# First version of a pre-LayerNorm graph-attention layer: a two-mask fp16 matmul path with a runtime-selected fp32 row-softmax fallback, in raw Bass with hand-written semaphores

A Trainium2 kernel in raw Bass, reviewed for correctness before it was run.

## The reference

~~~python
import numpy as np
import jax
import jax.numpy as jnp
def _softmax(x, axis=-1):
    return jax.nn.softmax(x, axis=axis)
def _gelu(x):
    return jax.nn.gelu(x, approximate=True)
def _silu(x):
    return jax.nn.silu(x)
def _sigmoid(x):
    return jax.nn.sigmoid(x)
def _layernorm(x, axis=-1, eps=1e-5):
    m = jnp.mean(x, axis=axis, keepdims=True)
    v = jnp.var(x, axis=axis, keepdims=True)
    return (x - m) / jnp.sqrt(v + eps)
def _scatter_add(tgt, idx, src, axis=0):
    return tgt.at[idx].add(src)
def _segment_sum(src, seg, n):
    return jax.ops.segment_sum(src, seg, n)
kernel_name = 'mk_adj_preln_d1_adj_64_45dae1'
def setup_inputs(seed: int = 0):
    np.random.seed(seed)
    _w = jnp.asarray
    def _rec_inputs():
        import jax
        import jax.numpy as jnp
        _gk = jax.random.key(seed)
        x = -9.806e-05 + 1 * jax.random.normal(jax.random.fold_in(_gk, 1), (8192, 64), jnp.float32)
        _w = (1.0 + jnp.arange(8192, dtype=jnp.float32)) ** -0.5
        _w = _w / _w.mean()
        _pij = jnp.clip(0.000488281 * _w[:, None] * _w[None, :], 0.0, 1.0)
        _a = jax.random.uniform(jax.random.fold_in(_gk, 2), (8192, 8192)) < _pij
        adj = _a.astype(jnp.int32)
        return x, adj
    x, adj = _rec_inputs()
    def _L0_gnn_setup():
        import jax, jax.numpy as jnp
        import numpy as np
        ALPHA = 0.2
        NEG_BIG = jnp.float32(-9000000000000000.0)
        key = jax.random.key(seed)
        k1, k2, k3, k4 = jax.random.split(key, 4)
        N, F_IN, F_OUT = (8192, 64, 64)
        inputs = jax.random.normal(k1, (N, F_IN), dtype=jnp.float32)
        adj = jax.random.randint(k2, (N, N), 0, 2, dtype=jnp.int32)
        gain = 1.414
        lim_w = gain * np.sqrt(6.0 / (F_IN + F_OUT))
        W = jax.random.uniform(k3, (F_IN, F_OUT), dtype=jnp.float32, minval=-lim_w, maxval=lim_w)
        lim_a = gain * np.sqrt(6.0 / (2 * F_OUT + 1))
        a = jax.random.uniform(k4, (2 * F_OUT, 1), dtype=jnp.float32, minval=-lim_a, maxval=lim_a)
        return {'inputs': inputs, 'adj': adj, 'W': W, 'a': a}
    _L0_gnn_all = _L0_gnn_setup()
    _L0_gnn_in = {k: v for k, v in _L0_gnn_all.items() if k in ('W', 'a', )}
    del _L0_gnn_all
    return {
        "x": x,
        "adj": adj,
        "L0_gnn_W": _L0_gnn_in["W"],
        "L0_gnn_a": _L0_gnn_in["a"],
    }
def reference(x, adj, L0_gnn_W, L0_gnn_a):
    import jax
    import jax.numpy as jnp
    def _L0_gnn_ref(inputs, adj, W, a):
        import jax, jax.numpy as jnp
        import numpy as np
        ALPHA = 0.2
        NEG_BIG = jnp.float32(-9000000000000000.0)
        Wh = inputs @ W
        F_out = W.shape[1]
        a_src = a[:F_out, 0]
        a_dst = a[F_out:, 0]
        e = (Wh @ a_src)[:, None] + (Wh @ a_dst)[None, :]
        e = jnp.where(e > 0, e, ALPHA * e)
        scores = jnp.where(adj > 0, e, NEG_BIG)
        attention = jax.nn.softmax(scores, axis=1)
        h_prime = attention @ Wh
        return jax.nn.elu(h_prime)
    h = jnp.maximum(_layernorm(x, axis=-1), 0.0)
    x = x + _L0_gnn_ref(h, adj, L0_gnn_W, L0_gnn_a)
    return x
_drawn_inputs = setup_inputs
def setup_inputs(seed=0):
    import zlib
    import numpy as np
    out = dict(_drawn_inputs(seed))
    spreads = {}
    factors = {}
    for name, (base, spread) in spreads.items():
        noise = np.random.default_rng([zlib.crc32(name.encode()), seed]).standard_normal(out[name].shape)
        drawn = base * np.exp(spread * noise) if base else spread * noise
        out[name] = jnp.asarray(drawn.astype(out[name].dtype))
    for name, factor in factors.items():
        out[name] = (out[name] * factor).astype(out[name].dtype)
    return out
~~~

## The kernel

A first version; none has passed the check yet.

The kernel normalises x, projects it, and replaces the 8192×8192 softmax by two masked matmuls, since the exponential of a leaky ReLU factors into a row term and a column term on each side of zero. Adjacency tiles become ±1 in fp16, are transposed on TensorE, and are compared with s > −d to give a positive and a negative mask. The masks multiply hi/lo fp16 features and denominators, so the sums keep nearly fp32 accuracy. If the spread of d or the size of W is outside the safe range, every engine takes a plain fp32 softmax path instead.

~~~python
import concourse.bass as bass
from concourse import mybir
from contextlib import ExitStack
def gat_preln_program(nc, x, adj, w, a, out):
    fp32 = mybir.dt.float32
    fp16 = mybir.dt.float16
    i32 = mybir.dt.int32
    ALU = mybir.AluOpType
    ACT = mybir.ActivationFunctionType
    AX = mybir.AxisListType
    MAX = bass.bass_isa.ReduceOp.max
    ADD = bass.bass_isa.ReduceOp.add
    P = 128
    N, F = x.shape
    T = N // P
    HALVES = P // F
    Q = T // HALVES
    ALPHA = 0.2
    EPS = 1e-5
    SPAN = 8.5
    LO = 2048.0
    VTOP = 32000.0
    DTOP = 16384.0
    OFF = -1.0e38
    IB = 1024
    NB = N // IB
    RT = IB // P
    JC = 512
    JP = 256
    JT = JP // P
    NS = N // JP
    SLOTS = 4
    SPL = JC // JP
    CYC = SLOTS * SPL
    W = JT * IB
    WA = 1280
    DW = 32
    GW = 3
    ROUNDS = [range(r, min(r + GW, RT)) for r in range(0, RT, GW)]
    OW = 2 * F + 2
    x_t = x.rearrange("(t p) f -> p t f", p=P)
    out_t = out.rearrange("(t p) f -> p t f", p=P)
    adj_t = adj.rearrange("(t p) j -> p t j", p=P)
    ctx = ExitStack()
    with ctx:
        def sb(name, shape, dt=fp32):
            return ctx.enter_context(nc.sbuf_tensor(name, shape, dt))
        def sem(name):
            return ctx.enter_context(nc.semaphore(name))
        ring = sb("ring", [P, SLOTS * RT * JC], i32)
        slots = ring[:, :].rearrange("p (s t j) -> p s t j", s=SLOTS, t=RT)
        gen_adj = ring[:, 0:N]
        s_rows = sb("s_rows", [P, N])
        d_rows = s_rows
        feat = sb("feat", [P, 2 * T * P], fp16)
        feats = feat[:, :].rearrange("p (k t c) -> p k t c", k=2, t=T)
        gen_p = feat[:, :].bitcast(fp32)
        den_w = sb("den_w", [P, 2, T, 2], fp16)
        den_pad = sb("den_pad", [P, 2, 2, JT, DW], fp16)
        mask = sb("mask", [P, 2, RT, JP], fp16)
        big = sb("big", [P, 13 * 1024])
        hT = big[:, 0:4096]
        wh = big[:, 4096:8192].rearrange("p (t f) -> p t f", t=T)
        xa = big[:, 8192:12288].rearrange("p (t f) -> p t f", t=T)
        scr = hT.rearrange("p (t f) -> p t f", t=T)
        fscaled = xa
        gen_pT = big[:, 8192:8192 + 2 * 512]
        gen_x = big[:, 10240:10240 + F]
        gen_o = big[:, 10304:10304 + F]
        gen_e = big[:, 10368:10368 + F]
        big16 = big[:, :].bitcast(fp16)
        code = big16[:, 0:2 * W].rearrange("p (b w) -> p b w", b=2)
        m_pos = big16[:, 2 * W:4 * W].rearrange("p (b w) -> p b w", b=2)
        m_neg = big16[:, 4 * W:6 * W].rearrange("p (b w) -> p b w", b=2)
        fast0 = 3 * W
        acc_sb = big[:, fast0:fast0 + 2 * IB].rearrange("p (k i) -> p k i", k=2)
        den_sb = big[:, fast0 + 2 * IB:fast0 + 2 * IB + 512]
        at = fast0 + 2 * IB + 512
        num = big[:, at:at + RT * F].rearrange("p (t f) -> p t f", t=RT)
        num2 = big[:, at + 512:at + 1024].rearrange("p (t f) -> p t f", t=RT)
        elu = big[:, at + 1024:at + 1536].rearrange("p (t f) -> p t f", t=RT)
        res = big[:, at + 1536:at + 2048].rearrange("p (t f) -> p t f", t=RT)
        w2 = sb("w2", [P, F])
        a2 = sb("a2", [F, 2])
        wT = sb("wT", [F, P])
        wa = sb("wa", [P, 2])
        wa_src = sb("wa_src", [P, P])
        wa_dst = sb("wa_dst", [P, P])
        ident = sb("ident", [P, P])
        ident16 = sb("ident16", [P, P], fp16)
        join = sb("join", [P, F])
        den_join = sb("den_join", [P, 2, 2])
        ones_n = sb("ones_n", [P, P])
        mean_wh = sb("mean_wh", [P, F])
        stat = sb("stat", [P, 6, T])
        sd = sb("sd", [P, 2, T])
        neg_d = sb("neg_d", [P, T])
        ext = sb("ext", [P, 4])
        allx = sb("allx", [P, 4])
        sc = sb("sc", [P, 12])
        flag = sb("flag", [P, 1], i32)
        e_pos = sb("e_pos", [P, T])
        e_neg = sb("e_neg", [P, T])
        scaled = sb("scaled", [P, T])
        row_pos = sb("row_pos", [P, T])
        row_neg = sb("row_neg", [P, T])
        dd = sb("dd", [P, 4, RT])
        g1 = sb("g1", [P, 8])
        minus_half = sc[:, 11:12]
        w_sq = stat[:, 4, 0:F]
        res_dummy = g1[:, 7:8]
        bank = [ctx.enter_context(nc.psum_tensor(f"bank{k}", [P, 512], fp32)) for k in range(8)]
        tr = [bank[k][:, :].bitcast(fp16) for k in (0, 1)]
        acc = [[bank[2], bank[3]], [bank[4], bank[5]]]
        den = bank[6]
        end = bank[7]
        x_in, w_in = sem("x_in"), sem("w_in")
        adj_in = [sem(f"adj_in{k}") for k in range(SLOTS)]
        adj_used = sem("adj_used")
        mask_used = sem("mask_used")
        coded = sem("coded")
        neg_act = sem("neg_act")
        masks_dve = sem("masks_dve")
        masks_free = sem("masks_free")
        pad_ready = sem("pad_ready")
        acc_act, acc_dve = sem("acc_act"), sem("acc_dve")
        round_pe, round_dve = sem("round_pe"), sem("round_dve")
        elu_in, elu_out = sem("elu_in"), sem("elu_out")
        res_in, res_done, stored = sem("res_in"), sem("res_done"), sem("stored")
        dve, pe_s, act_s, pool_s = sem("dve"), sem("pe_s"), sem("act_s"), sem("pool_s")
        pool_waits = sem("pool_waits")
        consts, sums, xn_ready, relu_done = sem("consts"), sem("sums"), sem("xn_ready"), sem("relu_done")
        sq_done, rt_done, centered = sem("sq_done"), sem("rt_done"), sem("centered")
        xT_done = sem("xT_done")
        wT_done, wTc, wa_done, wac = sem("wT_done"), sem("wTc"), sem("wa_done"), sem("wac")
        wh_pe, wh_copied, sd_pe, sd_copied = sem("wh_pe"), sem("wh_copied"), sem("sd_pe"), sem("sd_copied")
        sr_pe, sr_copied = sem("sr_pe"), sem("sr_copied")
        ext_ready, ext_all, scal, exps = sem("ext_ready"), sem("ext_all"), sem("scal"), sem("exps")
        fsc_ready, fhi_ready, fts = sem("fsc_ready"), sem("fhi_ready"), sem("fts")
        rows_ready, mean_pe, flag_ready = sem("rows_ready"), sem("mean_pe"), sem("flag_ready")
        g_in, g_x, g_dr_pe, g_dr = sem("g_in"), sem("g_x"), sem("g_dr_pe"), sem("g_dr")
        g_score, g_exp, g_tr, g_trc = sem("g_score"), sem("g_exp"), sem("g_tr"), sem("g_trc")
        g_pv, g_read, g_n, g_e, g_o, g_st = (sem("g_pv"), sem("g_read"), sem("g_n"), sem("g_e"),
                                             sem("g_o"), sem("g_st"))
        def is_fast(eng):
            eng.wait_ge(flag_ready, 1)
            return eng.value_load(flag[0:1, 0:1], min_val=0, max_val=1)
        block = ctx.enter_context(nc.Block())
        @block.sync
        def _(sp):
            sp.dma_start(w2[0:F, :], w).then_inc(w_in, 16)
            sp.dma_start(w2[F:P, :], w).then_inc(w_in, 16)
            for k in range(2):
                sp.dma_start(a2[:, k:k + 1], a[k * F:(k + 1) * F, :]).then_inc(w_in, 16)
            sp.dma_start(xa, x_t).then_inc(x_in, 16)
            def load(b, c, slot):
                sp.dma_start(slots[:, slot], adj_t[:, bass.ds(b * RT, RT), bass.ds(c * JC, JC)])\
                    .then_inc(adj_in[slot], 16)
            for k in range(SLOTS):
                load(0, k, k)
            fast = is_fast(sp)
            with sp.If(fast == 1):
                def turn(b, m, first):
                    for k in range(SLOTS):
                        sp.wait_ge(adj_used, (b * NS + m * CYC) - CYC + (k + 1) * SPL)
                        load(b, m * SLOTS + k, k)
                with sp.Fori(1, NS // CYC) as m:
                    turn(0, m, True)
                with sp.Fori(1, NB) as b:
                    with sp.Fori(0, NS // CYC) as m:
                        turn(b, m, False)
            with sp.If(fast == 0):
                for k in range(SLOTS):
                    sp.wait_ge(adj_in[k], 16)
                with sp.Fori(0, T) as t:
                    sp.wait_ge(g_score, t + 1)
                    sp.dma_start(gen_adj, adj[bass.ds(t * P, P), :]).then_inc(g_in, 16)
                    sp.wait_ge(g_o, t + 1)
                    sp.dma_start(gen_x, x[bass.ds(t * P, P), :]).then_inc(g_x, 16)
        @block.gpsimd
        def _(pool):
            def held():
                pool.sem_inc(pool_waits, 1)
            nc.gpsimd.memset(ident[:, :], 0.0).then_inc(pool_s, 1)
            nc.gpsimd.memset(join[:, :], 0.0).then_inc(pool_s, 1)
            nc.gpsimd.memset(den_join[:, :, :], 0.0).then_inc(pool_s, 1)
            nc.gpsimd.memset(ones_n[:, :], 1.0 / N).then_inc(pool_s, 1)
            nc.gpsimd.memset(den_pad[:, :, :, :, :], 0.0).then_inc(pool_s, 1)
            pool.wait_ge(pool_s, 5)
            def put(ap, value, base, pattern):
                return nc.gpsimd.affine_select(out=ap, in_=ap, compare_op=ALU.not_equal, fill=value,
                                               base=base, pattern=pattern, channel_multiplier=1)
            put(ident[:, :], 1.0, 0, [[-1, P]]).then_inc(pool_s, 1)
            put(join[:, :], 1.0, 0, [[-1, F]]).then_inc(pool_s, 1)
            pool.wait_ge(pool_s, 7)
            nc.gpsimd.tensor_copy(ident16[:, :], ident[:, :]).then_inc(pool_s, 1)
            put(join[:, :], 1.0 / LO, -F, [[-1, F]]).then_inc(pool_s, 1)
            put(den_join[:, :, :], 1.0, 0, [[-DW, 2], [-2 * DW, 2]]).then_inc(pool_s, 1)
            pool.wait_ge(pool_s, 10)
            put(den_join[:, :, :], 1.0 / LO, -1, [[-DW, 2], [-2 * DW, 2]]).then_inc(consts, 1)
            pool.wait_ge(ext_ready, 1)
            nc.gpsimd.partition_all_reduce(allx[:, 0:2], ext[:, 0:2], P, MAX).then_inc(ext_all, 1)
            nc.gpsimd.partition_all_reduce(allx[:, 2:3], ext[:, 2:3], P, ADD).then_inc(ext_all, 1)
            fast = is_fast(pool)
            with pool.If(fast == 1):
                pool.wait_ge(fts, 2)
                def pad(g, sj, buf):
                    pool.wait_ge(masks_free, g + 1)
                    held()
                    nc.gpsimd.tensor_copy(den_pad[:, buf, :, :, 0:2],
                                          den_w[:, :, bass.ds(sj * JT, JT), :]).then_inc(pad_ready, 1)
                with pool.Fori(0, NB) as b:
                    pool.wait_ge(res_done, b + 1)
                    held()
                    pool.dma_start(res, x_t[:, bass.ds(b * RT, RT), :]).then_inc(res_in, 16)
                    with pool.Fori(0, NS // 2) as m:
                        pad(b * NS + m * 2, m * 2, 0)
                        pad(b * NS + m * 2 + 1, m * 2 + 1, 1)
                    pool.wait_ge(res_done, b + 2)
                    held()
                    pool.dma_start(out_t[:, bass.ds(b * RT, RT), :], num).then_inc(stored, 16)
                    pool.wait_ge(stored, b * 16 + 16)
            with pool.If(fast == 0):
                with pool.Fori(0, T) as t:
                    pool.wait_ge(g_o, t + 2)
                    held()
                    pool.dma_start(out[bass.ds(t * P, P), :], gen_o).then_inc(g_st, 16)
                    pool.wait_ge(g_st, t * 16 + 16)
        @block.scalar
        def _(act):
            act.wait_ge(centered, 1)
            nc.scalar.activation(scr, xa, ACT.Square).then_inc(sq_done, 1)
            act.wait_ge(sums, 2)
            nc.scalar.activation(stat[:, 2, :], stat[:, 1, :], ACT.Sqrt).then_inc(rt_done, 1)
            for g in range(Q // 4):
                act.wait_ge(xT_done, g + 1)
                nc.scalar.activation(hT[:, bass.ts(g, 512)], bank[g % 2][:, :], ACT.Relu)\
                    .then_inc(relu_done, 1)
            s_view = s_rows[:, :].rearrange("p (q h c) -> p q h c", h=HALVES, c=P)
            for g in range(Q // 4 * HALVES):
                act.wait_ge(sr_pe, g + 1)
                nc.scalar.activation(s_view[:, 4 * (g // 2):4 * (g // 2) + 4, g % 2, :],
                                     bank[g % 2][:, :].rearrange("p (q c) -> p q c", q=4), ACT.Copy)\
                    .then_inc(sr_copied, 1)
            act.wait_ge(mean_pe, 1)
            nc.scalar.activation(mean_wh[:, :], end[:, 0:F], ACT.Copy).then_inc(act_s, 1)
            fast = is_fast(act)
            with act.If(fast == 1):
                act.wait_ge(scal, 1)
                nc.scalar.activation(e_pos[:, :], sd[:, 1, :], ACT.Exp, bias=sc[:, 0:1]).then_inc(exps, 1)
                nc.scalar.activation(e_neg[:, :], sd[:, 1, :], ACT.Exp, bias=sc[:, 1:2], scale=ALPHA)\
                    .then_inc(exps, 1)
                act.wait_ge(rows_ready, 1)
                nc.scalar.activation(row_pos[:, :], stat[:, 4, :], ACT.Exp, scale=1 - ALPHA)\
                    .then_inc(exps, 1)
                nc.scalar.activation(row_neg[:, :], stat[:, 5, :], ACT.Exp, scale=ALPHA - 1)\
                    .then_inc(exps, 1)
                for k in range(2):
                    act.wait_ge(fsc_ready, k + 1)
                    nc.scalar.activation(feats[:, k, :, 0:F], fscaled, ACT.Copy, scale=1 / LO)\
                        .then_inc(fhi_ready, 1)
                def convert(g, r, first):
                    slot, part = r // SPL, r % SPL
                    if first:
                        act.wait_ge(adj_in[slot], 16)
                    else:
                        act.wait_ge(adj_in[slot], (g - r) // CYC * 16 + 16)
                        act.wait_ge(mask_used, (g - 1) * JT)
                    nc.scalar.activation(mask[:, r % 2], slots[:, slot, :, bass.ts(part, JP)],
                                         ACT.Sign, bias=minus_half).then_inc(adj_used, 1)
                def negatives(g, buf):
                    act.wait_ge(coded, (g + 1) * JT)
                    act.wait_ge(masks_free, g + 1)
                    nc.scalar.activation(m_neg[:, buf, 0:WA], code[:, buf, 0:WA], ACT.Relu, scale=-1.0)\
                        .then_inc(neg_act, 1)
                LEAD = 2
                for r in range(LEAD):
                    convert(r, r, True)
                def turn(b, m, last):
                    for r in range(CYC):
                        g = b * NS + m * CYC + r
                        if not (last and r + LEAD >= CYC):
                            rr = (r + LEAD) % CYC
                            turn_no = b * (NS // CYC) + m + (r + LEAD) // CYC
                            slot, part = rr // SPL, rr % SPL
                            act.wait_ge(adj_in[slot], turn_no * 16 + 16)
                            act.wait_ge(mask_used, (g + 1) * JT)
                            nc.scalar.activation(mask[:, rr % 2], slots[:, slot, :, bass.ts(part, JP)],
                                                 ACT.Sign, bias=minus_half).then_inc(adj_used, 1)
                        negatives(g, r % 2)
                def finish(b):
                    act.wait_ge(masks_free, (b + 1) * NS + 2)
                    act.wait_ge(round_pe, b * len(ROUNDS))
                    for h in range(2):
                        nc.scalar.activation(acc_sb[:, 0, bass.ts(h, 512)], acc[0][h][:, :], ACT.Copy)\
                            .then_inc(acc_act, 1)
                    act.wait_ge(elu_in, b + 1)
                    nc.scalar.activation(elu, elu, ACT.Exp).then_inc(elu_out, 1)
                with act.Fori(0, NB - 1) as b:
                    with act.Fori(0, NS // CYC) as m:
                        turn(b, m, False)
                    finish(b)
                with act.Fori(0, NS // CYC - 1) as m:
                    turn(NB - 1, m, False)
                turn(NB - 1, NS // CYC - 1, True)
                finish(NB - 1)
            with act.If(fast == 0):
                with act.Fori(0, T) as t:
                    act.wait_ge(g_score, t + 2)
                    nc.scalar.activation(gen_p, gen_p, ACT.Exp, bias=g1[:, 1:2], accum_out=g1[:, 2:3])\
                        .then_inc(g_exp, 1)
                    act.wait_ge(g_n, t + 1)
                    nc.scalar.activation(gen_e, gen_e, ACT.Exp).then_inc(g_e, 1)
        @block.vector
        def _(v):
            chain = [0]
            def link(ins):
                chain[0] += 1
                ins.then_inc(dve, 1)
                v.wait_ge(dve, chain[0])
            def over_f(ap):
                return ap.unsqueeze(2).to_broadcast([P, T, F])
            nc.vector.memset(minus_half, -0.5).then_inc(consts, 1)
            v.wait_ge(wT_done, 1)
            nc.vector.tensor_copy(wT[:, 0:F], end[0:F, 0:F]).then_inc(wTc, 1)
            nc.vector.tensor_copy(wT[:, F:P], end[0:F, 0:F]).then_inc(wTc, 1)
            v.wait_ge(wa_done, 1)
            link(nc.vector.tensor_copy(wa[:, :], bank[6][:, 0:2]))
            nc.vector.tensor_copy(wa_src[:, :], wa[:, 0:1].to_broadcast([P, P])).then_inc(wac, 1)
            nc.vector.tensor_copy(wa_dst[:, :], wa[:, 1:2].to_broadcast([P, P])).then_inc(wac, 1)
            v.wait_ge(x_in, 16)
            link(nc.vector.tensor_reduce(stat[:, 0, :], xa, AX.X, ALU.add))
            link(nc.vector.tensor_scalar(stat[:, 0, :], stat[:, 0, :], 1.0 / F, None, ALU.mult))
            nc.vector.tensor_tensor(xa, xa, over_f(stat[:, 0, :]), ALU.subtract).then_inc(centered, 1)
            v.wait_ge(sq_done, 1)
            nc.vector.tensor_reduce(stat[:, 0, :], scr, AX.X, ALU.add).then_inc(sums, 1)
            v.wait_ge(sums, 1)
            nc.vector.tensor_scalar(stat[:, 1, :], stat[:, 0, :], 1.0 / F, EPS, ALU.mult, ALU.add)\
                .then_inc(sums, 1)
            v.wait_ge(sums, 2)
            v.wait_ge(rt_done, 1)
            link(nc.vector.reciprocal(stat[:, 3, :], stat[:, 2, :]))
            link(nc.vector.tensor_tensor(stat[:, 4, :], stat[:, 3, :], stat[:, 3, :], ALU.mult))
            link(nc.vector.tensor_tensor(stat[:, 4, :], stat[:, 4, :], stat[:, 1, :], ALU.mult))
            link(nc.vector.tensor_scalar(stat[:, 4, :], stat[:, 4, :], -0.5, 1.5, ALU.mult, ALU.add))
            link(nc.vector.tensor_tensor(stat[:, 3, :], stat[:, 3, :], stat[:, 4, :], ALU.mult))
            nc.vector.tensor_tensor(xa, xa, over_f(stat[:, 3, :]), ALU.mult).then_inc(xn_ready, 1)
            v.wait_ge(sd_pe, 1)
            sdv = sd[:, :, :].rearrange("p k (q h) -> p q h k", h=HALVES)
            for h in range(HALVES):
                link(nc.vector.tensor_copy(sdv[:, :, h, :],
                                           bank[4 + h][:, 0:2 * Q].rearrange("p (q k) -> p q k", k=2)))
            link(nc.vector.tensor_scalar(neg_d[:, :], sd[:, 1, :], -1.0, None, ALU.mult))
            link(nc.vector.tensor_reduce(ext[:, 0:1], sd[:, 1, :], AX.X, ALU.max))
            link(nc.vector.tensor_reduce(ext[:, 1:2], neg_d[:, :], AX.X, ALU.max))
            v.wait_ge(w_in, 64)
            link(nc.vector.tensor_tensor(w_sq, w2[:, :], w2[:, :], ALU.mult))
            nc.vector.tensor_reduce(ext[:, 2:3], w_sq, AX.X, ALU.add).then_inc(ext_ready, 1)
            whv = big[:, 4096:8192].rearrange("p (q h f) -> p q h f", h=HALVES, f=F)
            for g in range(Q // 8):
                for h in range(HALVES):
                    n = g * HALVES + h
                    v.wait_ge(wh_pe, n + 1)
                    nc.vector.tensor_copy(whv[:, 8 * g:8 * g + 8, h, :],
                                          bank[2 + h][:, :].rearrange("p (q f) -> p q f", q=8))\
                        .then_inc(wh_copied, 1)
            v.wait_ge(wh_copied, Q // 8 * HALVES)
            v.wait_ge(ext_all, 2)
            link(nc.vector.tensor_tensor(sc[:, 2:3], allx[:, 0:1], allx[:, 1:2], ALU.add))
            link(nc.vector.tensor_scalar(sc[:, 3:4], sc[:, 2:3], SPAN, None, ALU.is_le))
            link(nc.vector.tensor_scalar(sc[:, 4:5], allx[:, 2:3], 1e-20, None, ALU.is_ge))
            link(nc.vector.tensor_tensor(sc[:, 3:4], sc[:, 3:4], sc[:, 4:5], ALU.mult))
            link(nc.vector.tensor_scalar(sc[:, 4:5], allx[:, 2:3], 1e20, None, ALU.is_le))
            nc.vector.tensor_tensor(flag[:, :], sc[:, 3:4], sc[:, 4:5], ALU.mult).then_inc(flag_ready, 1)
            chained = chain[0]
            fast = is_fast(v)
            with v.If(fast == 1):
                link(nc.vector.tensor_scalar(sc[:, 0:1], allx[:, 0:1], -1.0, None, ALU.mult))
                nc.vector.tensor_scalar(sc[:, 1:2], allx[:, 0:1], -ALPHA, None, ALU.mult)\
                    .then_inc(scal, 1)
                link(nc.vector.tensor_scalar(sc[:, 5:6], allx[:, 2:3], 0.25 * float(F) ** 0.5,
                                             0.5 * float(F) ** 0.5, ALU.mult, ALU.add))
                link(nc.vector.reciprocal(sc[:, 6:7], sc[:, 5:6]))
                link(nc.vector.tensor_scalar(stat[:, 4, :], sd[:, 0, :], allx[:, 0:1], 0.0,
                                             ALU.add, ALU.min))
                nc.vector.tensor_scalar(stat[:, 5, :], sd[:, 0, :], allx[:, 0:1], 0.0,
                                        ALU.add, ALU.max).then_inc(rows_ready, 1)
                for k, e in enumerate((e_pos, e_neg)):
                    v.wait_ge(exps, k + 1)
                    link(nc.vector.tensor_scalar(den_w[:, k, :, 0], e[:, :], DTOP, None, ALU.mult))
                    link(nc.vector.tensor_scalar(scaled[:, :], e[:, :], DTOP * LO, None, ALU.mult))
                    link(nc.vector.scalar_tensor_tensor(den_w[:, k, :, 1], den_w[:, k, :, 0], -LO,
                                                        scaled[:, :], ALU.mult, ALU.add))
                    link(nc.vector.tensor_scalar(scaled[:, :], e[:, :], sc[:, 6:7], VTOP * LO,
                                                 ALU.mult, ALU.mult))
                    nc.vector.tensor_tensor(fscaled, wh, over_f(scaled[:, :]), ALU.mult)\
                        .then_inc(fsc_ready, 1)
                    v.wait_ge(fhi_ready, k + 1)
                    nc.vector.scalar_tensor_tensor(feats[:, k, :, F:P], feats[:, k, :, 0:F], -LO,
                                                   fscaled, ALU.mult, ALU.add).then_inc(fts, 1)
                    v.wait_ge(fts, k + 1)
                v.wait_ge(act_s, 1)
                v.wait_ge(exps, 4)
                v.wait_ge(sr_copied, Q // 4 * HALVES)
                nc.vector.memset(res_dummy, 0.0).then_inc(res_done, 1)
                def step(b, sj, buf):
                    g = b * NS + sj
                    v.wait_ge(neg_act, g + 1)
                    for u in range(JT):
                        v.wait_ge(mask_used, g * JT + u + 1)
                        nc.vector.scalar_tensor_tensor(
                            code[:, buf, bass.ts(u, IB)], s_rows[:, bass.ds(b * IB, IB)],
                            neg_d[:, bass.ds(sj * JT + u, 1)], tr[u][:, :], ALU.is_gt, ALU.subtract)\
                            .then_inc(coded, 1)
                    v.wait_ge(masks_free, g + 1)
                    v.wait_ge(coded, (g + 1) * JT)
                    nc.vector.tensor_scalar(m_pos[:, buf, :], code[:, buf, :], 0.0, None, ALU.is_equal)
                    nc.vector.tensor_scalar(m_neg[:, buf, WA:W], code[:, buf, WA:W], -1.0, None,
                                            ALU.is_equal).then_inc(masks_dve, 1)
                def lk(ins, val):
                    ins.then_inc(dve, 1)
                    v.wait_ge(dve, val)
                with v.Fori(0, NB) as b:
                    with v.Fori(0, NS // 2) as m:
                        step(b, m * 2, 0)
                        step(b, m * 2 + 1, 1)
                    v.wait_ge(masks_free, (b + 1) * NS + 2)
                    for h in range(2):
                        nc.vector.tensor_copy(acc_sb[:, 1, bass.ts(h, 512)], acc[1][h][:, :])\
                            .then_inc(acc_dve, 1)
                    nc.vector.tensor_copy(den_sb, den[:, :]).then_inc(acc_dve, 1)
                    v.wait_ge(stored, b * 16)
                    per = 2 * len(ROUNDS) + 5
                    c = chain[0]
                    step_no = 0
                    for r, tiles in enumerate(ROUNDS):
                        n = len(tiles)
                        v.wait_ge(round_pe, b * len(ROUNDS) + r + 1)
                        ends = end[:, 0:n * OW].rearrange("p (t c) -> p t c", c=OW)
                        pos = row_pos[:, bass.ds(b * RT + tiles[0], n)]
                        neg = row_neg[:, bass.ds(b * RT + tiles[0], n)]
                        t0, t1 = tiles[0], tiles[0] + n
                        nc.vector.tensor_tensor(num[:, t0:t1, :], ends[:, :, 0:F],
                                                pos.unsqueeze(2).to_broadcast([P, n, F]), ALU.mult)
                        nc.vector.tensor_tensor(num2[:, t0:t1, :], ends[:, :, F:2 * F],
                                                neg.unsqueeze(2).to_broadcast([P, n, F]), ALU.mult)
                        nc.vector.tensor_tensor(dd[:, 0, t0:t1], ends[:, :, 2 * F], pos, ALU.mult)
                        nc.vector.tensor_tensor(dd[:, 1, t0:t1], ends[:, :, 2 * F + 1], neg, ALU.mult)\
                            .then_inc(round_dve, 1)
                    v.wait_ge(round_dve, b * len(ROUNDS) + len(ROUNDS))
                    CH = 8
                    def tie(ins, k):
                        ins.then_inc(dve, 1)
                        v.wait_ge(dve, b * CH + c + k)
                    def wide(ap):
                        return ap.unsqueeze(2).to_broadcast([P, RT, F])
                    nc.vector.tensor_tensor(num, num, num2, ALU.add)
                    tie(nc.vector.tensor_tensor(dd[:, 0, :], dd[:, 0, :], dd[:, 1, :], ALU.add), 1)
                    tie(nc.vector.tensor_scalar(dd[:, 2, :], dd[:, 0, :], 0.0, None, ALU.is_equal), 2)
                    tie(nc.vector.tensor_tensor(dd[:, 0, :], dd[:, 0, :], dd[:, 2, :], ALU.add), 3)
                    tie(nc.vector.reciprocal(dd[:, 3, :], dd[:, 0, :]), 4)
                    tie(nc.vector.tensor_scalar(dd[:, 3, :], dd[:, 3, :], sc[:, 5:6], DTOP / VTOP,
                                                ALU.mult, ALU.mult), 5)
                    nc.vector.tensor_tensor(num, num, wide(dd[:, 3, :]), ALU.mult)
                    tie(nc.vector.tensor_tensor(num2, mean_wh[:, :].unsqueeze(1).to_broadcast([P, RT, F]),
                                                wide(dd[:, 2, :]), ALU.mult), 6)
                    tie(nc.vector.tensor_tensor(num, num, num2, ALU.add), 7)
                    nc.vector.tensor_scalar(elu, num, 0.0, None, ALU.min).then_inc(elu_in, 1)
                    v.wait_ge(res_in, b * 16 + 16)
                    tie(nc.vector.scalar_tensor_tensor(num, num, 0.0, res, ALU.max, ALU.add), 8)
                    v.wait_ge(elu_out, b + 1)
                    nc.vector.scalar_tensor_tensor(num, elu, -1.0, num, ALU.add, ALU.add)\
                        .then_inc(res_done, 1)
            with v.If(fast == 0):
                v.wait_ge(act_s, 1)
                v.wait_ge(sr_copied, Q // 4 * HALVES)
                d_view = d_rows[:, :].rearrange("p (q h c) -> p q h c", h=HALVES, c=P)
                for g in range(Q // 4 * HALVES):
                    v.wait_ge(g_dr_pe, g + 1)
                    nc.vector.tensor_copy(d_view[:, 4 * (g // 2):4 * (g // 2) + 4, g % 2, :],
                                          bank[g % 2][:, :].rearrange("p (q c) -> p q c", q=4))\
                        .then_inc(g_dr, 1)
                v.wait_ge(g_dr, Q // 4 * HALVES)
                nc.vector.memset(gen_e, 0.0).then_inc(g_score, 1)
                v.wait_ge(g_score, 1)
                nc.vector.memset(gen_o, 0.0).then_inc(g_o, 1)
                v.wait_ge(g_o, 1)
                GCH = 12
                with v.Fori(0, T) as t:
                    def tie(ins, k):
                        ins.then_inc(dve, 1)
                        v.wait_ge(dve, chained + t * GCH + k)
                    v.wait_ge(g_in, t * 16 + 16)
                    v.wait_ge(g_pv, t)
                    tie(nc.vector.tensor_scalar(gen_p, gen_adj, 0.0, OFF, ALU.is_le, ALU.mult), 1)
                    tie(nc.vector.tensor_tensor(gen_p, gen_p, d_rows[:, :], ALU.add), 2)
                    tie(nc.vector.tensor_reduce(g1[:, 0:1], gen_p, AX.X, ALU.max), 3)
                    s_col = sd[:, 0, bass.ds(t, 1)]
                    tie(nc.vector.tensor_scalar(gen_p, gen_p, s_col, None, ALU.add), 4)
                    tie(nc.vector.tensor_scalar(g1[:, 0:1], g1[:, 0:1], s_col, None, ALU.add), 5)
                    tie(nc.vector.scalar_tensor_tensor(g1[:, 3:4], g1[:, 0:1], ALPHA, g1[:, 0:1],
                                                       ALU.mult, ALU.max), 6)
                    tie(nc.vector.tensor_scalar(g1[:, 1:2], g1[:, 3:4], -1.0, None, ALU.mult), 7)
                    nc.vector.scalar_tensor_tensor(gen_p, gen_p, ALPHA, gen_p, ALU.mult, ALU.max)\
                        .then_inc(g_score, 1)
                    for c in range(T // 4):
                        v.wait_ge(g_tr, t * (T // 4) + c + 1)
                        nc.vector.tensor_copy(gen_pT[:, bass.ts(c % 2, 512)], bank[c % 2][:, :])\
                            .then_inc(g_trc, 1)
                    v.wait_ge(g_pv, t + 1)
                    v.wait_ge(g_exp, t + 1)
                    tie(nc.vector.reciprocal(g1[:, 4:5], g1[:, 2:3]), 8)
                    v.wait_ge(g_st, t * 16)
                    tie(nc.vector.tensor_scalar(gen_o, bank[2][:, 0:F], g1[:, 4:5], None, ALU.mult), 9)
                    nc.vector.tensor_scalar(gen_e, gen_o, 0.0, None, ALU.min).then_inc(g_n, 1)
                    v.wait_ge(g_x, t * 16 + 16)
                    tie(nc.vector.scalar_tensor_tensor(gen_o, gen_o, 0.0, gen_x, ALU.max, ALU.add), 10)
                    v.wait_ge(g_e, t + 1)
                    tie(nc.vector.tensor_scalar(gen_e, gen_e, -1.0, None, ALU.add), 11)
                    tie(nc.vector.tensor_tensor(gen_o, gen_e, gen_o, ALU.add), 12)
                    nc.vector.tensor_copy(g1[:, 5:6], g1[:, 4:5]).then_inc(g_o, 1)
        @block.tensor
        def _(pe):
            pe.wait_ge(consts, 2)
            pe.wait_ge(w_in, 64)
            nc.tensor.transpose(end[0:F, 0:F], w2[0:F, :], ident[0:F, 0:F]).then_inc(wT_done, 1)
            pe.wait_ge(wTc, 2)
            nc.tensor.matmul(bank[6][:, 0:2], wT[:, :], a2[:, :], start=True, stop=True)\
                .then_inc(wa_done, 1)
            pe.wait_ge(xn_ready, 1)
            for g in range(Q // 4):
                if g >= 2:
                    pe.wait_ge(relu_done, g - 1)
                for u in range(4):
                    q = 4 * g + u
                    last = nc.tensor.transpose(bank[g % 2][:, bass.ts(u, P)],
                                               xa[:, 2 * q:2 * q + 2, :].rearrange("p t f -> p (t f)"),
                                               ident[:, :])
                last.then_inc(xT_done, 1)
            pe.wait_ge(wac, 2)
            pe.wait_ge(relu_done, Q // 4)
            for q in range(Q):
                for h in range(HALVES):
                    hp = slice(h * F, (h + 1) * F)
                    last = nc.tensor.matmul(bank[4 + h][:, 2 * q:2 * q + 2], hT[hp, bass.ts(q, P)],
                                            wa[hp, :], start=True, stop=True)
            last.then_inc(sd_pe, 1)
            for g in range(Q // 8):
                for h in range(HALVES):
                    n = g * HALVES + h
                    hp = slice(h * F, (h + 1) * F)
                    if g:
                        pe.wait_ge(wh_copied, n - 1)
                    for u in range(8):
                        q = 8 * g + u
                        last = nc.tensor.matmul(bank[2 + h][:, bass.ts(u, F)], hT[hp, bass.ts(q, P)],
                                                w2[hp, :], start=True, stop=True)
                    last.then_inc(wh_pe, 1)
            for g in range(Q // 4 * HALVES):
                h = g % 2
                hp = slice(h * F, (h + 1) * F)
                if g >= 2:
                    pe.wait_ge(sr_copied, g - 1)
                nc.tensor.matmul(bank[h][:, :], wa_src[hp, :], hT[hp, bass.ts(g // 2, 512)],
                                 start=True, stop=True).then_inc(sr_pe, 1)
            pe.wait_ge(wh_copied, Q // 8 * HALVES)
            for t in range(T):
                last = nc.tensor.matmul(end[:, 0:F], ones_n[:, :], wh[:, t, :],
                                        start=(t == 0), stop=(t == T - 1))
            last.then_inc(mean_pe, 1)
            fast = is_fast(pe)
            with pe.If(fast == 1):
                pe.wait_ge(fts, 2)
                pe.wait_ge(act_s, 1)
                pe.wait_ge(sr_copied, Q // 4 * HALVES)
                nc.tensor.transpose(tr[0][:, 0:P], ident16[:, :], ident16[:, :]).then_inc(neg_act, 2)
                nc.tensor.transpose(tr[0][:, 0:P], ident16[:, :], ident16[:, :]).then_inc(masks_free, 2)
                def transposes(g, buf, first):
                    pe.wait_ge(adj_used, g + 1)
                    for u in range(JT):
                        if not first:
                            pe.wait_ge(coded, (g - 1) * JT + u + 1)
                        for r in range(RT):
                            last = nc.tensor.transpose(tr[u][:, bass.ts(r, P)],
                                                       mask[:, buf, r, bass.ts(u, P)], ident16[:, :])
                        last.then_inc(mask_used, 1)
                def products(b, sj, buf, start, stop):
                    g = b * NS + sj
                    pe.wait_ge(masks_dve, g + 1)
                    pe.wait_ge(neg_act, g + 3)
                    for u in range(JT):
                        s0, s1 = start and u == 0, stop and u == JT - 1
                        for k, m in enumerate((m_pos, m_neg)):
                            for h in range(2):
                                nc.tensor.matmul(acc[k][h][:, :],
                                                 feats[:, k, bass.ds(sj * JT + u, 1), :]
                                                 .rearrange("p t c -> p (t c)"),
                                                 m[:, buf, u * IB + h * 512:u * IB + (h + 1) * 512],
                                                 start=s0, stop=s1)
                    pe.wait_ge(pad_ready, g + 1)
                    for u in range(JT):
                        s0, s1 = start and u == 0, stop and u == JT - 1
                        for k, m in enumerate((m_pos, m_neg)):
                            for h in range(2):
                                p0 = (2 * k + h) * DW
                                last = nc.tensor.matmul(den[p0:p0 + DW, :], den_pad[:, buf, k, u, :],
                                                        m[:, buf, u * IB + h * 512:u * IB + (h + 1) * 512],
                                                        start=s0, stop=s1, tile_position=(0, p0))
                    last.then_inc(masks_free, 1)
                def pair(b, sj, start, stop, final):
                    g = b * NS + sj
                    transposes(g + 1, 1, False)
                    products(b, sj, 0, start, False)
                    if not final:
                        transposes(g + 2, 0, False)
                    products(b, sj + 1, 1, False, stop)
                def block_steps(b, final):
                    pair(b, 0, True, False, False)
                    with pe.Fori(1, NS // 2 - 1) as m:
                        pair(b, m * 2, False, False, False)
                    pair(b, NS - 2, False, True, final)
                    pe.wait_ge(acc_act, 2 * b + 2)
                    pe.wait_ge(acc_dve, 3 * b + 3)
                    for r, tiles in enumerate(ROUNDS):
                        pe.wait_ge(round_dve, b * len(ROUNDS) + r)
                        for n, t in enumerate(tiles):
                            cols = bass.ts(t, P)
                            for k in range(2):
                                nc.tensor.matmul(end[:, n * OW + k * F:n * OW + (k + 1) * F],
                                                 acc_sb[:, k, cols], join[:, :], start=True, stop=True)
                            last = nc.tensor.matmul(end[:, n * OW + 2 * F:(n + 1) * OW],
                                                    den_sb[:, bass.ts(t % 4, P)],
                                                    den_join[:, t // 4, :], start=True, stop=True)
                        last.then_inc(round_pe, 1)
                transposes(0, 0, True)
                with pe.Fori(0, NB - 1) as b:
                    block_steps(b, False)
                block_steps(NB - 1, True)
            with pe.If(fast == 0):
                pe.wait_ge(sr_copied, Q // 4 * HALVES)
                for g in range(Q // 4 * HALVES):
                    h = g % 2
                    hp = slice(h * F, (h + 1) * F)
                    if g >= 2:
                        pe.wait_ge(g_dr, g - 1)
                    nc.tensor.matmul(bank[h][:, :], wa_dst[hp, :], hT[hp, bass.ts(g // 2, 512)],
                                     start=True, stop=True).then_inc(g_dr_pe, 1)
                with pe.Fori(0, T) as t:
                    pe.wait_ge(g_exp, t + 1)
                    pe.wait_ge(g_o, t + 1)
                    def turn_p(c):
                        pe.wait_ge(g_trc, t * (T // 4) + c - 1 if c >= 2 else t * (T // 4))
                        for u in range(4):
                            last = nc.tensor.transpose(bank[c % 2][:, bass.ts(u, P)],
                                                       gen_p[:, bass.ts(4 * c + u, P)], ident[:, :])
                        last.then_inc(g_tr, 1)
                    turn_p(0)
                    for c in range(T // 4):
                        if c + 1 < T // 4:
                            turn_p(c + 1)
                        pe.wait_ge(g_trc, t * (T // 4) + c + 1)
                        for u in range(4):
                            j = 4 * c + u
                            last = nc.tensor.matmul(bank[2][:, 0:F],
                                                    gen_pT[:, (c % 2) * 512 + u * P:(c % 2) * 512 + (u + 1) * P],
                                                    wh[:, j, :], start=(j == 0), stop=(j == T - 1))
                    last.then_inc(g_pv, 1)
_INS = ["x", "adj", "L0_gnn_W", "L0_gnn_a"]
def kernel(**inputs):
    import numpy as _np
    import concourse.bacc as _bacc
    from concourse import mybir as _mybir
    from concourse.bass_utils import run_bass_kernel_spmd as _run
    nc = _bacc.Bacc("TRN2", target_bir_lowering=False, num_devices=1)
    arrays, args = {}, []
    for name in _INS:
        arr = _np.ascontiguousarray(inputs[name])
        arrays[f"in_{name}"] = arr
        args.append(nc.dram_tensor(f"in_{name}", arr.shape, _mybir.dt.from_np(arr.dtype),
                                   kind="ExternalInput").ap())
    shape = arrays["in_x"].shape
    args.append(nc.dram_tensor("out_x", shape, _mybir.dt.float32, kind="ExternalOutput").ap())
    gat_preln_program(nc, *args)
    r = _run(nc, [arrays], core_ids=[0])
    return r.results[0]["out_x"]
~~~

## The check

The check is the build for the chip, then a run in the instruction-level simulator with its race detector on. The run must end, and the outputs must be finite and agree with the reference within bounds. The ways it can end:

A. it passes
B. a data race: two accesses to the same memory (SBUF, PSUM or DRAM) that nothing orders, a PSUM bank conflict among them
C. a semaphore race: a wait that different increments can meet, or an increment or clear that is not ordered with a wait and can change what the wait sees
D. deadlock or hang: instructions wait on each other for ever, whether the build finds the cycle, the simulator stops, or the run times out
E. NaN or inf turns up in an output or on the way
F. wrong values: finite, but they differ from the reference by more than the check allows
G. a read of memory that was never written or still holds another tile's data, or an access out of bounds
H. the build refuses the kernel: no space, an operand or instruction that the hardware rules do not allow, or a check of the builder such as low-precision accumulation
I. the chip stops the program with an error

## The review, before the run

**Masks and transposes (fast path).** With g = b·32 + sj, ACT fills `mask[:, g%2]`. The conversion of g+2 waits `mask_used >= (g+1)*JT`, so both transposes of g have finished reading. PE rewrites `tr[u]` only after `coded >= (g-1)*JT+u+1`, when DVE has read that bank for g−1. At a block edge, `transposes(g + 2, 0, False)` needs conversion 32, which ACT does at r=6 of the last turn. The final block skips both sides (`last and r + LEAD >= CYC`, `final`).

**Code and mask buffers.** PE primes `neg_act` and `masks_free` by 2.
- DVE's `neg_act >= g+1` means ACT has read the code of g−2.
- `masks_free >= g+1` means products g−2 are done. It guards `m_pos`, both parts of `m_neg`, and `den_pad`.
- PE waits `masks_dve >= g+1`, `neg_act >= g+3` and `pad_ready >= g+1`.
- `neg_act` has two producers. ACT's first increment needs `coded`, which needs PE's increment, so they are ordered.
- Tracing g = 0, 1, 2 and 30 to 33 finds no cycle.

**Adjacency ring.** Each slot gets 32 loads, so `adj_in` ends at 512, and the last conversion waits 31·16+16 = 512. SP reloads slot k after `adj_used >= 8(turn-1)+2(k+1)`, which is exactly its two readers.

**Block end.** ACT copies banks 2 and 3, DVE copies banks 4, 5 and 6, and PE waits for 2b+2 and 3b+3. Three rounds share `end`, using at most 390 columns. They alternate through `round_pe` and `round_dve`. `acc_sb` is guarded by `round_pe >= 3b` on ACT, `num` by `stored`, and `res` by `res_done`. There are eight `tie` calls per block, matching `CH = 8`.

**PSUM.** `den` opens four groups in one bank, one per 32-partition quadrant. The Trainium skill's PSUM page says a starting matmul clears its bank only on the quadrants it writes, so these groups do not clear each other. The 64-row half matmuls write different banks for each half. No two engines touch one bank unordered.

**Aliases in `big`.** `code` and `m_pos` cover hT, which is dead after `sr_copied`. `m_neg` and `acc_sb` cover wh, which is dead after `act_s` and `fts`. `num` and `res` cover `fscaled`, whose ACT read is closed by `fhi_ready`. SBUF comes to about 196 KiB of roughly 208. PSUM uses exactly eight banks.

**Algebra and ranges.** The code is 0 for an edge with e>0, −1 for an edge with e≤0, and 1 or 2 for no edge. Row factors exp(0.8·min(s+dmax,0)) and exp(−0.8·max(s+dmax,0)) reproduce the softmax up to a common scale. `sc[:, 5:6]` is 8(0.5+0.5‖W‖²), which is at least 8‖W‖, so the high features stay at or below 32000. Low parts reach about 16384. With span ≤ 8.5 the smallest denominator weight is about 3.3, so `is_equal` 0 marks only rows without edges. Those rows get `mean_wh`, as the reference's uniform softmax does.

**Fallback.** The span of d is estimated near 8.5, so either path may run. The DVE chain counts 12 per trip, matching `GCH`. `gen_pT` halves are reused only after PE has passed their matmuls. `g_st` guards `gen_o`. A row without edges gives exp(0) everywhere, hence the mean.

**Initialisation.** Pool waits on its own results (5, 7, 10) before `consts`. PE needs both `consts` increments. All den rows and `end` columns are written before they are read.

**Least trust.** The DVE epilogue leaves some same-engine pairs to program order. `elu` reads `num`, and the `tie(..., 8)` instruction overwrites it with no wait on that reader; this is write-after-read on an in-order engine. Every read-after-write there has a wait on the writer or on a later instruction. The other doubts are builder limits: `then_inc(neg_act, 2)` on a compute instruction (the skill's overview speaks of increments of 1), explicit `tile_position`, and many register-valued waits.

Chances: A 0.58, B 0.10, C 0.05, D 0.06, E 0.02, F 0.06, G 0.03, H 0.09, I 0.01.

Forecast: A

## The result

The version passed the check.

## Why

The run ended, the race detector reported nothing and the values agreed. There is no earlier try and no run with a part left out, so the explanation below is read from the code. The small slips named here were not run.

**Mask pipeline.** With JT = 2, ACT refills a `mask` buffer for step g+2 only after `act.wait_ge(mask_used, (g + 1) * JT)`, so both transposes of step g have read it. PE rewrites `tr[u]` only after `pe.wait_ge(coded, (g - 1) * JT + u + 1)`, when DVE has read that bank for the previous step. Waiting for `g * JT` in the first line would let ACT overwrite a mask that PE may still be reading.

**Two-deep reuse of code and masks.** PE primes `neg_act` and `masks_free` with 2, because the first two steps have no earlier user. DVE's `v.wait_ge(neg_act, g + 1)` therefore means that ACT has finished g−2. PE's `pe.wait_ge(neg_act, g + 3)` means that ACT has finished g. PE and ACT both increment `neg_act`, but ACT's first increment needs `coded`, which needs PE's increment, so the order is fixed. Without the priming, DVE would wait for `neg_act >= 1` while ACT waits for `coded >= 2`, and the first step would never be coded.

**Block edges.** The last pair of a block runs the next block's first transposes, and ACT supplies that conversion two steps early. Both stop together at the end, through `if not final` on PE and `if not (last and r + LEAD >= CYC)` on ACT. Dropping only ACT's test would make it wait for a 33rd load of slot 0, which SP never issues.

**Ring.** SP waits 8(turn−1)+2(k+1) conversions, which ends with the second reader of slot k. Each slot has its own semaphore and one load in flight.

**Tick counts.** The fast epilogue has eight `tie` calls per trip, as `CH = 8` says; the fallback has twelve, as `GCH = 12` says. `chained = chain[0]` is saved before the fast branch traces its twelve links. Using the later count in the fallback would wait for increments that never run.

**Denominator bank.** Four groups start in one bank, each on its own 32 partitions. The Trainium skill's PSUM page says that a starting matmul clears bits only in the quadrants it writes. Packing two groups into one quadrant would let one start erase the other's accumulation state.

**Numerics.** High features stay at or below 32000, where an fp16 step is 16. The rounding error is at most 8, and 8 × 2048 = 16384 fits fp16. With `LO` at 8192 the low part could reach 65536, past fp16's largest value. The gate `SPAN` keeps every scaled denominator weight at or above about 3.3, so a zero denominator means a row without edges.

**Not settled.** The spread of d is estimated close to 8.5, and nothing shown says which branch was taken. One of the two main paths was therefore probably not run at all, and for that path the argument rests on reading alone. The margin of the value check is not shown either.

## On a chip

The pass does not show that the chip handles the four accumulation groups in `den` or the unwaited overwrite of `num` after `elu` reads it in the same way; the first is supported by the measurements on the Trainium skill's PSUM page, the second only by the review's in-order reasoning and by the strict FIFO queue that the same page gives VectorE. Speed is not shown, and behaviour on silicon for either branch was not run.

## The review in hindsight

The forecast was right. For the fast branch, what it rested on was counting semaphore values across the block edge: the conversion of step 32 at r = 6 of the last turn, and the matching tests `last and r + LEAD >= CYC` and `final`. The order of the two producers of `neg_act` was also closed by a dependency rather than by appearance.

The doubts about the builder were fair to raise from the pages, and the result closes those in the code that was built: it accepted `then_inc(neg_act, 2)`, `tile_position=(0, p0)` and the register-valued waits.

The real weakness is the balance. The review says of the span that "either path may run", yet gives the fallback one short paragraph. It checks the count of twelve but does not mention that `chained` must be saved before the fast branch adds its links, nor count `g_tr` against `g_trc`. If the fallback was the branch taken, the forecast rested on its thinnest part.

## What to carry to other kernels

In a hand-synchronised pipeline, write each wait as "which step of which engine is finished", include the priming increments, and check it at the first two steps, at a block edge and at the last step. When one semaphore has two producers and a wait counts only part of their increments, find the dependency that orders them. When a kernel chooses a branch at run time, work out which branch the test data reaches, and give the other one a full trace, because a pass says nothing of its execution.
